# Splitting the cross-attention key exponential, transposes and copies into two PSUM-bank halves

A Trainium2 kernel in raw Bass, reviewed for correctness before it was run.

## The reference

~~~python
import numpy as np
import jax
import jax.numpy as jnp
def _softmax(x, axis=-1):
    return jax.nn.softmax(x, axis=axis)
def _gelu(x):
    return jax.nn.gelu(x, approximate=True)
def _silu(x):
    return jax.nn.silu(x)
def _sigmoid(x):
    return jax.nn.sigmoid(x)
def _layernorm(x, axis=-1, eps=1e-05):
    m = jnp.mean(x, axis=axis, keepdims=True)
    v = jnp.var(x, axis=axis, keepdims=True)
    return (x - m) / jnp.sqrt(v + eps)
def _scatter_add(tgt, idx, src, axis=0):
    return tgt.at[idx].add(src)
def _segment_sum(src, seg, n):
    return jax.ops.segment_sum(src, seg, n)
kernel_name = 'mk_decoder_preln_d1_seqx_r4_62c8fa'
def setup_inputs(seed: int=0):
    np.random.seed(seed)
    _w = jnp.asarray
    def _rec_inputs():
        import jax
        import jax.numpy as jnp
        _rk = jax.random.key(seed)
        x = -0.0003929 + 0.9999 * jax.random.normal(jax.random.fold_in(_rk, 1), (16, 128, 1024), jnp.float32)
        _lenS = 128 - jax.random.randint(jax.random.fold_in(_rk, 7), (16,), 0, max(1, 128 // 4) + 1, jnp.int32)
        _lenS2 = 128 - jax.random.randint(jax.random.fold_in(_rk, 8), (16,), 0, max(1, 128 // 4) + 1, jnp.int32)
        _ctx_4096P = jax.random.normal(jax.random.fold_in(_rk, 11), (16, 16, 1024), jnp.float32)
        _ctx_4096c = jax.random.dirichlet(jax.random.fold_in(_rk, 511), 0.3 * jnp.ones((16,), jnp.float32), (16, 128))
        _ctx_4096t = jnp.einsum('bsk,bkd->bsd', _ctx_4096c, _ctx_4096P)
        _ctx_4096t = _ctx_4096t * jax.lax.rsqrt(jnp.mean(jnp.square(_ctx_4096t)) + 1e-12) * 0.953939
        ctx_4096 = 2.81802e-05 + 1.00001 * (_ctx_4096t + 0.3 * jax.random.normal(jax.random.fold_in(_rk, 611), (16, 128, 1024), jnp.float32))
        return (x, ctx_4096)
    x, ctx_4096 = _rec_inputs()
    def _L0_attn_setup():
        import jax, jax.numpy as jnp
        import numpy as np
        D_MODEL = 1024
        N_HEADS = 32
        HEAD_DIM = D_MODEL // N_HEADS
        CLIP_QKV = 8.0
        ALIBI_BIAS_MAX = 8.0
        LN_EPS = 1e-05
        def _alibi_slopes(n_heads: int, bias_max: float) -> jnp.ndarray:
            next_pow2 = 2 ** int(np.ceil(np.log2(n_heads)))
            m = np.arange(1, next_pow2 + 1, dtype=np.float32) * (bias_max / next_pow2)
            slopes = 1.0 / np.power(2.0, m)
            if next_pow2 != n_heads:
                slopes = np.concatenate([slopes[1::2], slopes[::2]])[:n_heads]
            return jnp.asarray(slopes)
        def _layer_norm(x, w, b):
            mu = jnp.mean(x, axis=-1, keepdims=True)
            var = jnp.mean(jnp.square(x - mu), axis=-1, keepdims=True)
            return (x - mu) * jax.lax.rsqrt(var + LN_EPS) * w + b
        key = jax.random.key(seed)
        ks = jax.random.split(key, 3)
        B, S = (1, 512)
        hidden_states = jax.random.normal(ks[0], (B, S, D_MODEL), dtype=jnp.float32)
        Wqkv = jax.random.normal(ks[1], (3 * D_MODEL, D_MODEL), dtype=jnp.float32) * 0.02
        Wout = jax.random.normal(ks[2], (D_MODEL, D_MODEL), dtype=jnp.float32) * 0.02
        return {'hidden_states': hidden_states, 'Wqkv': Wqkv, 'q_ln_w': jnp.ones((D_MODEL,), jnp.float32), 'q_ln_b': jnp.zeros((D_MODEL,), jnp.float32), 'k_ln_w': jnp.ones((D_MODEL,), jnp.float32), 'k_ln_b': jnp.zeros((D_MODEL,), jnp.float32), 'Wout': Wout}
    _L0_attn_all = _L0_attn_setup()
    _L0_attn_in = {k: v for k, v in _L0_attn_all.items() if k in ('Wqkv', 'q_ln_w', 'q_ln_b', 'k_ln_w', 'k_ln_b', 'Wout')}
    del _L0_attn_all
    def _L0_xattn_setup():
        import jax, jax.numpy as jnp
        import numpy as np
        DIM = 128
        HEADS = 8
        DIM_HEAD = 64
        HIDDEN = HEADS * DIM_HEAD
        SCALE = DIM_HEAD ** (-0.5)
        key = jax.random.key(seed)
        ks = jax.random.split(key, 9)
        b, n = (8, 1024)
        std = 1.0 / np.sqrt(DIM)
        return {'q': jax.random.normal(ks[0], (b, DIM, n), jnp.float32), 'k': jax.random.normal(ks[1], (b, DIM, n), jnp.float32), 'v': jax.random.normal(ks[2], (b, DIM, n), jnp.float32), 'Wq': jax.random.normal(ks[3], (HIDDEN, DIM), jnp.float32) * std, 'Wk': jax.random.normal(ks[4], (HIDDEN, DIM), jnp.float32) * std, 'Wv': jax.random.normal(ks[5], (HIDDEN, DIM), jnp.float32) * std, 'Wo': jax.random.normal(ks[6], (DIM, HIDDEN), jnp.float32) * (1.0 / np.sqrt(HIDDEN)), 'bo': jax.random.normal(ks[7], (DIM,), jnp.float32) * 0.01, 'g': jnp.ones((1, DIM, 1), jnp.float32)}
    _L0_xattn_all = _L0_xattn_setup()
    _L0_xattn_in = {k: v for k, v in _L0_xattn_all.items() if k in ('Wq', 'Wk', 'Wv', 'Wo', 'bo', 'g')}
    del _L0_xattn_all
    def _L0_ffn_setup():
        import jax, jax.numpy as jnp
        import numpy as np
        GROUP = 64
        def dequant_q40(w, s, out_features, in_features):
            msb = w >> 4
            lsb = (w & 15 ^ 8) - 8
            g = jnp.concatenate([msb, lsb], axis=1).reshape(-1, GROUP)
            deq = g.astype(s.dtype) * s[:, None]
            return deq.reshape(out_features, in_features)
        key = jax.random.key(seed)
        ks = jax.random.split(key, 7)
        dim, hidden = (1024, 2752)
        B, S = (2, 512)
        def packed(k, din, dout):
            return jax.random.randint(k, (din * dout // GROUP // 2, GROUP), -128, 128, dtype=jnp.int32)
        def scales(k, din, dout):
            return (jax.random.uniform(k, (din * dout // GROUP,), dtype=jnp.float32) + 0.5) * 0.01
        x = jax.random.normal(ks[0], (B, S, dim), dtype=jnp.float32)
        w1 = packed(ks[1], dim, hidden)
        s1 = scales(ks[2], dim, hidden)
        w2 = packed(ks[3], hidden, dim)
        s2 = scales(ks[4], hidden, dim)
        w3 = packed(ks[5], dim, hidden)
        s3 = scales(ks[6], dim, hidden)
        return {'x': x, 'w1': w1, 's1': s1, 'w2': w2, 's2': s2, 'w3': w3, 's3': s3}
    _L0_ffn_all = _L0_ffn_setup()
    _L0_ffn_in = {k: v for k, v in _L0_ffn_all.items() if k in ('w1', 's1', 'w2', 's2', 'w3', 's3')}
    del _L0_ffn_all
    return {'x': x, 'ctx_4096': ctx_4096, 'L0_attn_Wqkv': _L0_attn_in['Wqkv'], 'L0_attn_q_ln_w': _L0_attn_in['q_ln_w'], 'L0_attn_q_ln_b': _L0_attn_in['q_ln_b'], 'L0_attn_k_ln_w': _L0_attn_in['k_ln_w'], 'L0_attn_k_ln_b': _L0_attn_in['k_ln_b'], 'L0_attn_Wout': _L0_attn_in['Wout'], 'L0_xattn_Wq': _L0_xattn_in['Wq'], 'L0_xattn_Wk': _L0_xattn_in['Wk'], 'L0_xattn_Wv': _L0_xattn_in['Wv'], 'L0_xattn_Wo': _L0_xattn_in['Wo'], 'L0_xattn_bo': _L0_xattn_in['bo'], 'L0_xattn_g': _L0_xattn_in['g'], 'L0_ffn_w1': _L0_ffn_in['w1'], 'L0_ffn_s1': _L0_ffn_in['s1'], 'L0_ffn_w2': _L0_ffn_in['w2'], 'L0_ffn_s2': _L0_ffn_in['s2'], 'L0_ffn_w3': _L0_ffn_in['w3'], 'L0_ffn_s3': _L0_ffn_in['s3']}
def reference(x, ctx_4096, L0_attn_Wqkv, L0_attn_q_ln_w, L0_attn_q_ln_b, L0_attn_k_ln_w, L0_attn_k_ln_b, L0_attn_Wout, L0_xattn_Wq, L0_xattn_Wk, L0_xattn_Wv, L0_xattn_Wo, L0_xattn_bo, L0_xattn_g, L0_ffn_w1, L0_ffn_s1, L0_ffn_w2, L0_ffn_s2, L0_ffn_w3, L0_ffn_s3):
    import jax
    import jax.numpy as jnp
    def _L0_attn_ref(hidden_states, Wqkv, q_ln_w, q_ln_b, k_ln_w, k_ln_b, Wout):
        import jax, jax.numpy as jnp
        import numpy as np
        D_MODEL = 1024
        N_HEADS = 32
        HEAD_DIM = D_MODEL // N_HEADS
        CLIP_QKV = 8.0
        ALIBI_BIAS_MAX = 8.0
        LN_EPS = 1e-05
        def _alibi_slopes(n_heads: int, bias_max: float) -> jnp.ndarray:
            next_pow2 = 2 ** int(np.ceil(np.log2(n_heads)))
            m = np.arange(1, next_pow2 + 1, dtype=np.float32) * (bias_max / next_pow2)
            slopes = 1.0 / np.power(2.0, m)
            if next_pow2 != n_heads:
                slopes = np.concatenate([slopes[1::2], slopes[::2]])[:n_heads]
            return jnp.asarray(slopes)
        def _layer_norm(x, w, b):
            mu = jnp.mean(x, axis=-1, keepdims=True)
            var = jnp.mean(jnp.square(x - mu), axis=-1, keepdims=True)
            return (x - mu) * jax.lax.rsqrt(var + LN_EPS) * w + b
        B, S, _ = hidden_states.shape
        qkv = jnp.einsum('bsd,ed->bse', hidden_states, Wqkv)
        qkv = jnp.clip(qkv, -CLIP_QKV, CLIP_QKV)
        q, k, v = jnp.split(qkv, [D_MODEL, 2 * D_MODEL], axis=-1)
        q = _layer_norm(q, q_ln_w, q_ln_b)
        k = _layer_norm(k, k_ln_w, k_ln_b)
        q = q.reshape(B, S, N_HEADS, HEAD_DIM)
        k = k.reshape(B, S, N_HEADS, HEAD_DIM)
        v = v.reshape(B, S, N_HEADS, HEAD_DIM)
        scale = HEAD_DIM ** (-0.5)
        scores = jnp.einsum('bqhd,bkhd->bhqk', q, k) * scale
        slopes = _alibi_slopes(N_HEADS, ALIBI_BIAS_MAX)
        pos = jnp.arange(S)
        rel = (pos[None, :] - pos[:, None]).astype(jnp.float32)
        scores = scores + slopes[None, :, None, None] * rel[None, None]
        causal = pos[None, :] <= pos[:, None]
        scores = jnp.where(causal[None, None], scores, jnp.float32(-1e+30))
        probs = jax.nn.softmax(scores, axis=-1)
        out = jnp.einsum('bhqk,bkhd->bqhd', probs, v).reshape(B, S, D_MODEL)
        return jnp.einsum('bsd,ed->bse', out, Wout)
    def _L0_xattn_ref(q, k, v, Wq, Wk, Wv, Wo, bo, g):
        import jax, jax.numpy as jnp
        import numpy as np
        DIM = 128
        HEADS = 8
        DIM_HEAD = 64
        HIDDEN = HEADS * DIM_HEAD
        SCALE = DIM_HEAD ** (-0.5)
        b = q.shape[0]
        qh = jnp.einsum('bcn,oc->bon', q, Wq).reshape(b, HEADS, DIM_HEAD, -1)
        kh = jnp.einsum('bcn,oc->bon', k, Wk).reshape(b, HEADS, DIM_HEAD, -1)
        vh = jnp.einsum('bcn,oc->bon', v, Wv).reshape(b, HEADS, DIM_HEAD, -1)
        qh = jax.nn.softmax(qh, axis=-2) * SCALE
        kh = jax.nn.softmax(kh, axis=-1)
        context = jnp.einsum('bhdn,bhen->bhde', kh, vh)
        out = jnp.einsum('bhde,bhdn->bhen', context, qh)
        out = out.reshape(b, HIDDEN, -1)
        out = jnp.einsum('bcn,oc->bon', out, Wo) + bo[None, :, None]
        norm = jnp.maximum(jnp.sqrt(jnp.sum(out * out, axis=1, keepdims=True)), 1e-12)
        return out / norm * g * np.sqrt(DIM)
    def _L0_ffn_ref(x, w1, s1, w2, s2, w3, s3):
        import jax, jax.numpy as jnp
        import numpy as np
        GROUP = 64
        def dequant_q40(w, s, out_features, in_features):
            msb = w >> 4
            lsb = (w & 15 ^ 8) - 8
            g = jnp.concatenate([msb, lsb], axis=1).reshape(-1, GROUP)
            deq = g.astype(s.dtype) * s[:, None]
            return deq.reshape(out_features, in_features)
        dim = x.shape[-1]
        hidden = w1.shape[0] * w1.shape[1] * 2 // dim
        W1 = dequant_q40(w1, s1, hidden, dim)
        W3 = dequant_q40(w3, s3, hidden, dim)
        W2 = dequant_q40(w2, s2, dim, hidden)
        a = jnp.einsum('bsd,hd->bsh', x, W1)
        b = jnp.einsum('bsd,hd->bsh', x, W3)
        h = jax.nn.silu(a) * b
        return jnp.einsum('bsh,dh->bsd', h, W2)
    x = x + _L0_attn_ref(_layernorm(x, axis=-1), L0_attn_Wqkv, L0_attn_q_ln_w, L0_attn_q_ln_b, L0_attn_k_ln_w, L0_attn_k_ln_b, L0_attn_Wout)
    x = x + _L0_xattn_ref(_layernorm(x, axis=-1), ctx_4096, ctx_4096, L0_xattn_Wq, L0_xattn_Wk, L0_xattn_Wv, L0_xattn_Wo, L0_xattn_bo, L0_xattn_g)
    x = x + _L0_ffn_ref(_layernorm(x, axis=-1), L0_ffn_w1, L0_ffn_s1, L0_ffn_w2, L0_ffn_s2, L0_ffn_w3, L0_ffn_s3)
    return x
_drawn_inputs = setup_inputs
def setup_inputs(seed=0):
    import zlib
    import numpy as np
    out = dict(_drawn_inputs(seed))
    spreads = {'L0_attn_q_ln_w': (1.0, 0.2),
     'L0_attn_q_ln_b': (0.0, 0.442),
     'L0_attn_k_ln_w': (1.0, 0.2),
     'L0_attn_k_ln_b': (0.0, 0.8),
     'L0_xattn_g': (1.0, 0.2)}
    factors = {}
    for name, (base, spread) in spreads.items():
        noise = np.random.default_rng([zlib.crc32(name.encode()), seed]).standard_normal(out[name].shape)
        drawn = base * np.exp(spread * noise) if base else spread * noise
        out[name] = jnp.asarray(drawn.astype(out[name].dtype))
    for name, factor in factors.items():
        out[name] = (out[name] * factor).astype(out[name].dtype)
    return out
~~~

## The kernel before

This version passed the check below.

Parts that the change does not touch are left out, as marked.

~~~python
import concourse.bass as bass
from concourse import mybir
from contextlib import ExitStack
F32 = mybir.dt.float32
F32R = mybir.dt.float32r
I32 = mybir.dt.int32
ALU = mybir.AluOpType
ACT = mybir.ActivationFunctionType
AX = mybir.AxisListType
P = 128
NB = 16
D = 1024
KT = D // P
N = 512
HEADS, HD = 32, 32
HG = P // HD
G = HEADS // HG
CLIP = 8.0
EPS = 1e-5
ALIBI_MAX = 8.0
MASKED = -1e30
XO = 512
XD = 64
XT = XO // P
FF = 2752
GROUP = 64
NT = -(-FF // P)
CHUNKS = 4 * D // N
QKV_CHUNKS = 3 * D // N
HALF = NB // 2
SL = HALF * P // N
DIM = P
def flat(ap):
    return ap.rearrange("p a b -> p (a b)")
class LayerNormT:
    def __init__(self, nc, sem, rows, columns, ident, half_neg, hi, lo, stats, moments):
        self.nc, self.rows, self.columns = nc, rows, columns
        self.ident, self.half_neg, self.hi, self.lo = ident, half_neg, hi, lo
# ... lines 39 to 47 left out
    def statistics(self, dve, n, p, rows):
# ... lines 49 to 54 left out
        nc.vector.tensor_scalar(self.moments[:, p, 2:3], self.moments[:, p, 0:1], -1.0, None, ALU.mult)
        nc.vector.tensor_scalar(self.moments[:, p, 3:4], self.moments[:, p, 1:2], EPS, None, ALU.add).then_inc(
            self.moments_done, 1)
    def normalise(self, pool, n, p, rows):
# ... lines 59 to 63 left out
        nc.gpsimd.tensor_scalar(self.rows[:, p, :], rows, self.moments[:, p, 2:3],
                                self.moments[:, p, 4:5], ALU.add, ALU.mult).then_inc(self.normalised, 1)
    def transpose(self, pe, n, p, bank):
        pe.wait_ge(self.normalised, n + 1)
# ... lines 68 to 72 left out
    def high(self, act, n, at, bank):
        act.wait_ge(self.transposed, n + 3)
        self.nc.scalar.activation(self.hi[:, at, :, :], bank, ACT.Copy).then_inc(self.hi_done, 1)
    def low(self, dve, n, at, bank):
        dve.wait_ge(self.hi_done, n + 1)
        self.nc.vector.tensor_tensor(self.lo[:, at, :, :], bank,
                                     self.hi[:, at, :, :].bitcast(F32), ALU.subtract).then_inc(self.lo_done, 1)
def program(nc, x, ctx_kv, w_attn, q_w, q_b, k_w, k_b, wqk, wv, wo, bo, g, w13, s13, w2, s2, shifts, out, qkv, x2, xt, xd, hid):
    top = ExitStack()
    with top:
        def sb(name, shape, dt=F32, where=top):
            return where.enter_context(nc.sbuf_tensor(name, shape, dt))
        def pb(name, shape, where=top):
            return where.enter_context(nc.psum_tensor(name, shape, F32))
        def sem(name):
            return top.enter_context(nc.semaphore(name))
# ... lines 89 to 115 left out
        run_feed_forward(finish_rows)
def constants(nc, sem, ident, half_neg):
    zeroed = sem("ident_zeroed")
    with nc.Block() as block:
        @block.gpsimd
        def _(pool):
            nc.gpsimd.memset(ident[:, :], 0.0).then_inc(zeroed, 1)
            pool.wait_ge(zeroed, 1)
            nc.gpsimd.affine_select(out=ident[:, :], in_=ident[:, :], compare_op=ALU.not_equal, fill=1.0, base=0,
# ... lines 125 to 128 left out
def qkv_phase(nc, sb, pb, sem, holds, ph, x, w_attn, qkv, ident, half_neg, ln_stats, ln_moments, w_hi, w_lo):
    PIECES = KT
    BANKS = 4
# ... lines 132 to 154 left out
    with nc.Block() as block:
# ... lines 156 to 185 left out
        def _(act):
            def high(c, r, dst):
                act.wait_ge(w_in[r % 2], (c * (PIECES // 2) + r // 2 + 1) * 16)
                nc.scalar.activation(dst[:, r, :], stage[:, r % 2, :], ACT.Copy).then_inc(w_hi_done, 1)
            act.sem_inc(stored, 16)
            for r in range(PIECES // 2):
# ... lines 192 to 205 left out
        def _(dve):
# ... lines 207 to 234 left out
            chunks(dve, chunk)
        @block.tensor
        def _(pe):
            pe.sem_inc(clipped, BANKS)
# ... lines 239 to 253 left out
def product(nc, out, pairs):
    for n, (left, right) in enumerate(pairs):
        last = nc.tensor.matmul(out, left, right, start=n == 0, stop=n == len(pairs) - 1)
    return last
def attention_phase(nc, sb, pb, sem, holds, ph, x, ctx_kv, w_attn, qkv, x2, xt, q_w, q_b, k_w, k_b, wqk, wv, wo, bo, g,
                    ident, half_neg, w_hi, w_lo, enter):
    hold_dve, hold_pool = holds
    enter_sync, enter_gpsimd, enter_scalar, enter_vector = enter
    bias = sb("alibi", [P, HEADS, P], F32, ph)
    kD = sb("kD", [P, G, HG, P], F32, ph)
    kT = sb("kT", [P, KT, XO], F32, ph)
    qkT = sb("qkT", [P, 2, KT, P], F32, ph)
    qk_in = sb("qk_in", [P, 2, D], F32, ph)
    SR = 3
# ... lines 268 to 270 left out
    wv_sb = sb("wv_sb", [P, XO], F32, ph)
    wo_sb = sb("wo_sb", [P, XT, P], F32, ph)
    cT = sb("cT", [P, XT, P], F32, ph)
    x1 = sb("x1", [P, D], F32, ph)
    wq_sb = sb("wqk_sb", [P, 2, XO], F32, ph)
    v_in = sb("v_in", [P, D], F32, ph)
    xn = sb("xn", [P, D], F32, ph)
    kE = sb("kE", [P, D], F32, ph)
    z = sb("z", [P, XT, P], F32, ph)
    qr = sb("qr", [P, SR, XO], F32, ph)
    qT = sb("qT", [P, XT, D], F32, ph)
    res = sb("res", [P, D], F32, ph)
    with ExitStack() as over:
        oT_hi = sb("oT_hi", [P, KT, P], F32R, over)
        oT_lo = sb("oT_lo", [P, KT, P], F32R, over)
    x2n = sb("x2n", [P, D], F32, ph)
    x2t = sb("x2t", [P, KT, P], F32, ph)
    rel = sb("rel", [P, P], F32, ph)
    ones = sb("ones", [P, P], F32, ph)
    affine = sb("affine", [P, 4, KT], F32, ph)
    bo_sb = sb("bo_sb", [P, 1], F32, ph)
    g_sb = sb("g_sb", [P, 1], F32, ph)
    qk_stats = sb("qk_stats", [P, 2, 12], F32, ph)
    qk_mom = sb("qk_mom", [P, 2, 5], F32, ph)
    neg_max = sb("neg_max", [P, G, HG], F32, ph)
    row_sum = sb("row_sum", [P, G, HG], F32, ph)
    row_rec = sb("row_rec", [P, G, HG], F32, ph)
    x2_st = sb("x2_st", [P, 12], F32, ph)
    x2_mo = sb("x2_mo", [P, 5], F32, ph)
    x1_stats = sb("x1_stats", [P, 12], F32, ph)
    x1_mom = sb("x1_mom", [P, 5], F32, ph)
    kneg = sb("kneg", [P, XT], F32, ph)
    ksum = sb("ksum", [P, XT], F32, ph)
    krec = sb("krec", [P, 2, XT], F32, ph)
    q_max = sb("q_max", [P, KT, 8], F32, ph)
    q_sum = sb("q_sum", [P, KT, 8], F32, ph)
    q_rec = sb("q_rec", [P, KT, 8], F32, ph)
    n_sq = sb("n_sq", [P, 2, KT], F32, ph)
    neg8 = sb("neg8", [P, KT], F32, ph)
    ctxT = qk_in[:, 1, :].rearrange("p (a b) -> p a b", a=KT)
    mT = qk_in[:, 0, 0:XO]
    y = v_in
    y_sq = kE
    bank_s = pb("bank_s", [P, N], ph)
    bank_q = pb("bank_q", [P, N], ph)
    bank_p = pb("bank_p", [P, HG, P], ph)
    bank_d = pb("bank_d", [P, XT, P], ph)
    pair_o = pb("pair_o", [P, 2 * N], ph)
    pair_k = pb("pair_k", [P, 2 * N], ph)
    norm_banks = [bank_q[:, :], flat(bank_d[:, :, :])]
    turn4 = [bank_s[:, :].rearrange("p (a b) -> p a b", a=4), bank_q[:, :].rearrange("p (a b) -> p a b", a=4),
             bank_p[:, :, :], bank_d[:, :, :]]
    names = ("qk_loaded v_loaded x_loaded ctx_loaded stored setup_in distances powers filled slopes masked gain w_in w_hi_done w_lo_done "
             "qk_stats qk_aggr qk_mom qk_rstd qk_norm a_done a_out kd_out c_done c_out "
             "s_done s_biased s_max s_exp s_rec s_norm p_done p_out o_done o_hi o_lo "
             "q_done q_maxed q_subbed q_exped q_summed q_recced q_normed d_done d_out "
             "k_done k_maxed k_exped kt_done kt_out k_recced m_done m_out b_done b_out z_done z_out "
             "x_done x1_done x1_stats x1_aggr x1_mom x1_rstd x1_norm copied "
             "y_done y_out y_squared y_gained n_done n_clamped n_pow r_done y_scaled fin "
             "x2_stats x2_aggr x2_mom x2_rstd x2_norm x2_turned x2_copied xt_stored").split()
    s = {n: sem("a_" + n) for n in names}
    STEPS = 12
# ... lines 333 to 339 left out
    W_PIECES = KT // 2
    def w_stage(n):
        return kT[:, 2 * n:2 * n + 2, :]
    def transpose_qk(pe, b):
        pe.wait_ge(s["qk_norm"], b + 1)
        for n in (2, 3, 0, 1):
            for j in range(4):
                last = nc.tensor.transpose(turn4[n][:, j, :], qk_in[:, n // 2, (n % 2 * 4 + j) * P:(n % 2 * 4 + j + 1) * P],
                                           ident[:, :])
            if n % 2:
                last.then_inc(s["a_done"], 1)
    def norm_qk_affine(act, b):
        for i in (1, 0):
            act.wait_ge(s["a_done"], 2 * b + 2 - i)
            for k in range(KT):
                last = nc.scalar.activation(qkT[:, i, k, :], turn4[2 * i + k // 4][:, k % 4, :], ACT.Identity,
                                            scale=affine[:, 2 * i, k:k + 1], bias=affine[:, 2 * i + 1, k:k + 1])
            last.then_inc(s["a_out"], 1)
    def transpose_context(pe, b):
        pe.wait_ge(s["ctx_loaded"], (b + 1) * 16)
        for k in range(KT):
            last = nc.tensor.transpose(pair_k[:, k * P:(k + 1) * P], ctx_in[:, k * P:(k + 1) * P], ident[:, :])
        last.then_inc(s["c_done"], 1)
    def context_out(act, b):
        act.wait_ge(s["c_done"], b + 1)
        nc.scalar.activation(qk_in[:, 1, :], pair_k[:, :], ACT.Copy).then_inc(s["c_out"], 1)
    def qk_statistics(dve, b):
        dve.wait_ge(s["qk_loaded"], (b + 1) * 16)
# ... lines 368 to 377 left out
        nc.vector.tensor_scalar(qk_mom[:, :, 2], qk_mom[:, :, 0], -1.0, None, ALU.mult)
        nc.vector.tensor_scalar(qk_mom[:, :, 3], qk_mom[:, :, 1], EPS, None, ALU.add).then_inc(s["qk_mom"], 1)
    def normalise_qk(pool, b):
        pool.wait_ge(s["qk_mom"], b + 1)
# ... lines 382 to 384 left out
        for i in range(2):
            last = nc.gpsimd.tensor_scalar(qk_in[:, i, :], qk_in[:, i, :], qk_mom[:, i, 2:3], qk_mom[:, i, 4:5],
                                           ALU.add, ALU.mult)
        last.then_inc(s["qk_norm"], 1)
    def key_blocks(dve, b):
# ... lines 390 to 394 left out
    def bias_scores(dve, b, t):
        dve.wait_ge(s["s_done"], b * G + t + 1)
        nc.vector.scalar_tensor_tensor(flat(sc[:, t % SR, :, :]), bank_s[:, :], float(HD) ** -0.5,
                                       flat(bias[:, t * HG:(t + 1) * HG, :]), ALU.mult, ALU.add).then_inc(
            s["s_biased"], 1)
    def maxima(dve, b, t):
# ... lines 401 to 403 left out
    def post_statistics(dve, b):
# ... lines 405 to 411 left out
        nc.vector.tensor_scalar(x2_mo[:, 2:3], x2_mo[:, 0:1], -1.0, None, ALU.mult)
        nc.vector.tensor_scalar(x2_mo[:, 3:4], x2_mo[:, 1:2], EPS, None, ALU.add).then_inc(s["x2_mom"], 1)
    def post_normalise(pool, b, projected):
        pool.wait_ge(s["x2_mom"], b - 1)
# ... lines 416 to 418 left out
        hold_pool()
        nc.gpsimd.tensor_scalar(x2n[:, :], res[:, :], x2_mo[:, 2:3], x2_mo[:, 4:5], ALU.add, ALU.mult).then_inc(
            s["x2_norm"], 1)
    def post_turn(pe, b, bank):
        pe.wait_ge(s["x2_norm"], b - 1)
        for k in range(KT):
            last = nc.tensor.transpose(bank[:, k * P:(k + 1) * P], ln_columns(x2n[:, :], k), ident[:, :])
        last.then_inc(s["x2_turned"], 1)
    def post_copy(act, b, bank):
        act.wait_ge(s["x2_turned"], b - 1)
        nc.scalar.activation(flat(x2t[:, :, :]), bank, ACT.Copy).then_inc(s["x2_copied"], 1)
    def post_store(sp, b):
        sp.wait_ge(s["x2_copied"], b - 1)
        sp.dma_start(xt[b - 2, :, :, :], x2t[:, :, :]).then_inc(s["xt_stored"], 16)
    def turn_sync(sp, b, own, cross, ahead, post):
# ... lines 434 to 437 left out
            sp.wait_ge(s["copied"], c + 1)
            sp.dma_start(x1[:, :], x[b, :, :]).then_inc(s["x_loaded"], 16)
        if ahead:
            sp.wait_ge(s["k_done"], (b + 1) * XT)
            sp.dma_start(ctx_in[:, :], ctx_kv[b + 1, :, :]).then_inc(s["ctx_loaded"], 16)
            sp.wait_ge(s["b_done"], b + 1)
            sp.dma_start(qk_in[:, :, :], qkv[b + 1, :, 0:2 * D].rearrange("p (a d) -> p a d", a=2)).then_inc(
                s["qk_loaded"], 16)
            sp.wait_ge(s["o_done"], b + 1)
        if own and not ahead:
            sp.wait_ge(s["b_done"], NB)
            sp.wait_ge(s["xt_stored"], HALF * 16)
            enter_sync(sp)
        if cross:
            sp.wait_ge(s["fin"], c + 1)
        if ahead:
            sp.dma_start(v_in[:, :], qkv[b + 1, :, 2 * D:3 * D]).then_inc(s["v_loaded"], 16)
        if cross:
            sp.dma_start(x2[c, :, :], res[:, :]).then_inc(s["stored"], 16)
    def turn_tensor(pe, b, own, cross, ahead, post):
        c = b - 1
        for t in range(STEPS):
            if post and t == 4:
                if own:
                    pe.wait_ge(s["kt_out"], b * XT + 2)
                post_turn(pe, b, pair_k)
            n = t - 2
            if own and 0 <= n < G:
                pe.wait_ge(s["s_norm"], b * G + n + 1)
                if n:
                    pe.wait_ge(s["p_out"], b * G + n)
                for j in range(HG):
                    last = nc.tensor.transpose(bank_p[:, j, :], sc[:, n % SR, j, :], ident[:, :])
                last.then_inc(s["p_done"], 1)
            if own and t < G:
                if t == 0:
                    pe.wait_ge(s["a_out"], 2 * b + 2)
                    pe.wait_ge(s["kd_out"], b + 1)
                else:
                    pe.wait_ge(s["s_biased"], b * G + t)
                nc.tensor.matmul(bank_s[:, :], qkT[:, 0, t, :], flat(kD[:, t, :, :]), start=True,
                                 stop=True).then_inc(s["s_done"], 1)
            n = t - 2
            if cross and 0 <= n < KT:
                if n % 4 == 0:
                    pe.wait_ge(s["x1_norm"], 2 * c + n // 4 + 1)
                if n:
                    pe.wait_ge(s["q_subbed"], c * KT + n)
                else:
                    pe.wait_ge(s["y_scaled"], b)
                nc.tensor.matmul(bank_q[:, :], xn[:, n * P:(n + 1) * P], wq_sb[:, 0, :], start=True,
                                 stop=True).then_inc(s["q_done"], 1)
            n = t - 3
            if own and 0 <= n < G:
                if n == 0:
                    pe.wait_ge(s["v_loaded"], (b + 1) * 16)
                if n == G // 2:
                    pe.wait_ge(s["m_out"], b * XT + 2)
                pe.wait_ge(s["p_out"], b * G + n + 1)
                for j in range(HG):
                    h = n * HG + j
                    last = nc.tensor.matmul(pair_o[j * HD:(j + 1) * HD, n * P:(n + 1) * P], v_in[:, h * HD:(h + 1) * HD],
                                            probT[:, n % 2, j, :], start=True, stop=True)
                if n == G - 1:
                    last.then_inc(s["o_done"], 1)
            if own and (i := k_tile(t)) is not None:
                if i == 0:
                    pe.wait_ge(s["c_out"], b + 1)
                else:
                    pe.wait_ge(s["kt_out"], b * XT + i)
                if post and i == 2:
                    pe.wait_ge(s["x2_copied"], b - 1)
                for e in range(2):
                    last = nc.tensor.matmul(pair_k[:, e * N:(e + 1) * N], wq_sb[:, 1, i * P:(i + 1) * P],
                                            ctx_in[:, e * N:(e + 1) * N], start=True, stop=True)
                last.then_inc(s["k_done"], 1)
            if own and (i := kt_tile(t)) is not None:
                pe.wait_ge(s["k_exped"], b * XT + i + 1)
                for k in range(KT):
                    last = nc.tensor.transpose(pair_k[:, k * P:(k + 1) * P], kE[:, k * P:(k + 1) * P], ident[:, :])
                last.then_inc(s["kt_done"], 1)
            if own and (i := m_tile(t)) is not None:
                if cross and i == 0:
                    pe.wait_ge(s["x1_done"], 2 * b)
                pe.wait_ge(s["kt_out"], b * XT + i + 1)
                if i == 2:
                    pe.wait_ge(s["s_biased"], (b + 1) * G)
                elif i:
                    pe.wait_ge(s["m_out"], b * XT + i)
                for k in range(KT):
                    last = nc.tensor.matmul(m_room[i], ctxT[:, k, :], kT[:, k, i * P:(i + 1) * P], start=k == 0,
                                            stop=k == KT - 1)
                last.then_inc(s["m_done"], 1)
            n = t - 4
            if cross and 0 <= n < KT:
                pe.wait_ge(s["q_normed"], c * KT + n + 1)
                if n:
                    pe.wait_ge(s["d_out"], c * KT + n)
                for j in range(XT):
                    last = nc.tensor.transpose(bank_d[:, j, :], qr[:, n % SR, j * P:(j + 1) * P], ident[:, :])
                last.then_inc(s["d_done"], 1)
            if own and t == STEPS - 2:
                pe.wait_ge(s["m_out"], (b + 1) * XT)
                for j in range(XT):
                    last = nc.tensor.matmul(pair_k[:, j * P:(j + 1) * P], wv_sb[:, j * P:(j + 1) * P],
                                            mT[:, j * P:(j + 1) * P], start=True, stop=True)
                last.then_inc(s["b_done"], 1)
            if own and t == STEPS - 1:
                pe.wait_ge(s["b_out"], b + 1)
                for j in range(XT):
                    last = nc.tensor.matmul(pair_k[:, N + j * P:N + (j + 1) * P], cT[:, j, :], wo_sb[:, j, :],
                                            start=True, stop=True)
                last.then_inc(s["z_done"], 1)
        if cross:
# ... lines 552 to 554 left out
            for e, bank in enumerate((bank_s, bank_q)):
                for j in range(XT):
                    last = nc.tensor.matmul(bank[:, :], z[:, j, :], qT[:, j, e * N:(e + 1) * N], start=j == 0,
                                            stop=j == XT - 1)
            last.then_inc(s["y_done"], 1)
        def project(e):
# ... lines 561 to 573 left out
        if cross:
            pe.wait_ge(s["y_squared"], c + 1)
            for k in range(KT):
                last = nc.tensor.matmul(pair_k[:, k:k + 1], y_sq[:, k * P:(k + 1) * P], ones[:, 0:1],
                                        start=True, stop=True)
            last.then_inc(s["n_done"], 1)
# ... lines 580 to 588 left out
        if cross:
# ... lines 590 to 592 left out
            for k in range(KT):
                last = nc.tensor.transpose(norm_banks[k // 4][:, k % 4 * P:(k % 4 + 1) * P],
                                           n_sq[:, 1, k:k + 1].to_broadcast([P, P]), ident[:, :])
            last.then_inc(s["r_done"], 1)
    def turn_scalar(act, b, own, cross, ahead, post):
        c = b - 1
        for t in range(STEPS):
            if post and t == 4:
                post_copy(act, b, pair_k[:, :])
            n = t - 2
            if own and 0 <= n < G:
                act.wait_ge(s["p_done"], b * G + n + 1)
                nc.scalar.activation(probT[:, n % 2, :, :], bank_p[:, :, :], ACT.Copy).then_inc(s["p_out"], 1)
            if own and t < G:
                act.wait_ge(s["s_max"], b * G + t + 1)
                for j in range(HG):
                    last = nc.scalar.activation(sc[:, t % SR, j, :], sc[:, t % SR, j, :], ACT.Exp,
                                                bias=neg_max[:, t, j:j + 1], accum_out=row_sum[:, t, j:j + 1])
                last.then_inc(s["s_exp"], 1)
            n = t - 2
            if cross and 0 <= n < KT:
                act.wait_ge(s["q_subbed"], c * KT + n + 1)
                nc.scalar.activation(qr[:, n % SR, :], qr[:, n % SR, :], ACT.Exp).then_inc(s["q_exped"], 1)
            n = t - 4
            if cross and 0 <= n < KT:
                act.wait_ge(s["d_done"], c * KT + n + 1)
                nc.scalar.activation(qT[:, :, n * P:(n + 1) * P], bank_d[:, :, :], ACT.Copy).then_inc(s["d_out"], 1)
            if own and (i := kt_tile(t)) is not None:
                act.wait_ge(s["kt_done"], b * XT + i + 1)
                nc.scalar.activation(kT[:, :, i * P:(i + 1) * P], pair_k[:, :].rearrange("p (a b) -> p a b", a=KT),
                                     ACT.Copy).then_inc(s["kt_out"], 1)
            if own and (i := k_tile(t)) is not None:
                act.wait_ge(s["k_maxed"], b * XT + i + 1)
                nc.scalar.activation(kE[:, :], pair_k[:, :], ACT.Exp, bias=kneg[:, i:i + 1],
                                     accum_out=ksum[:, i:i + 1]).then_inc(s["k_exped"], 1)
            if own and t == STEPS - 2:
                act.wait_ge(s["o_done"], b + 1)
                nc.scalar.activation(flat(oT_hi[:, :, :]), pair_o[:, :], ACT.Copy).then_inc(s["o_hi"], 1)
        if not own:
            act.wait_ge(s["x_done"], 2 * NB)
            enter_scalar(act, 0)
        if cross:
            act.wait_ge(s["y_done"], c + 1)
            for e, bank in enumerate((bank_s, bank_q)):
                last = nc.scalar.activation(y[:, e * N:(e + 1) * N], bank[:, :], ACT.Identity, bias=bo_sb[:, 0:1])
            last.then_inc(s["y_out"], 1)
            act.wait_ge(s["y_out"], c + 1)
            nc.scalar.activation(y_sq[:, :], y[:, :], ACT.Square).then_inc(s["y_squared"], 1)
            act.wait_ge(s["y_squared"], c + 1)
            nc.scalar.activation(y[:, :], y[:, :], ACT.Copy, scale=g_sb[:, 0:1]).then_inc(s["y_gained"], 1)
        if not own:
            enter_scalar(act, 1)
        if ahead:
            norm_qk_affine(act, b + 1)
            context_out(act, b + 1)
    def turn_gpsimd(pool, b, own, cross, ahead, post):
        c = b - 1
        for t in range(STEPS):
            if post and t == 3:
# ... lines 652 to 658 left out
            if cross and t == 6:
                pool.wait_ge(s["stored"], (c + 1) * 16)
                hold_pool(2)
                nc.gpsimd.tensor_scalar(res[:, :], x1[:, :], 1.0, 0.0, ALU.mult, ALU.add).then_inc(s["copied"], 1)
            n = t - 3
            if cross and 0 <= n < KT:
# ... lines 665 to 675 left out
        if own:
# ... lines 677 to 682 left out
            for e in range(2):
                nc.gpsimd.tensor_scalar(xn[:, e * N:(e + 1) * N], x1[:, e * N:(e + 1) * N], x1_mom[:, 2:3],
                                        x1_mom[:, 4:5], ALU.add, ALU.mult).then_inc(s["x1_norm"], 1)
        if cross:
            pool.wait_ge(s["copied"], c + 1)
            pool.wait_ge(s["y_scaled"], c + 2)
            nc.gpsimd.tensor_tensor(res[:, :], y[:, :], res[:, :], ALU.add).then_inc(s["fin"], 1)
    def turn_vector(dve, b, own, cross, ahead, post):
        c = b - 1
        for t in range(STEPS):
# ... lines 693 to 695 left out
            if cross and 0 <= n < KT:
                dve.wait_ge(s["q_exped"], c * KT + n + 1)
                nc.vector.tensor_reduce(q_sum[:, n, :], qr[:, n % SR, :].rearrange("p (h d) -> p h d", d=XD), AX.X,
                                        ALU.add).then_inc(s["q_summed"], 1)
            if own and 0 < t < G:
                bias_scores(dve, b, t)
            n = t - 3
            if cross and 0 <= n < KT:
                dve.wait_ge(s["q_summed"], c * KT + n + 1)
                nc.vector.reciprocal(q_rec[:, n, :], q_sum[:, n, :]).then_inc(s["q_recced"], 1)
            if own and 0 < t < G:
                maxima(dve, b, t)
# ... lines 708 to 714 left out
                                        bank_q[:, :].rearrange("p (h d) -> p h d", d=XD),
                                        q_max[:, n, :].unsqueeze(2).to_broadcast([P, 8, XD]),
                                        ALU.subtract).then_inc(s["q_subbed"], 1)
            if own and (i := k_tile(t)) is not None:
                dve.wait_ge(s["k_done"], b * XT + i + 1)
                nc.vector.tensor_reduce(kneg[:, i:i + 1], pair_k[:, :], AX.X, ALU.max, negate=True).then_inc(
                    s["k_maxed"], 1)
            if own and (i := m_tile(t)) is not None:
                dve.wait_ge(s["m_done"], b * XT + i + 1)
                nc.vector.tensor_copy(mT[:, i * P:(i + 1) * P], m_room[i]).then_inc(s["m_out"], 1)
            if own and t < G:
                dve.wait_ge(s["s_exp"], b * G + t + 1)
                nc.vector.reciprocal(row_rec[:, t, :], row_sum[:, t, :]).then_inc(s["s_rec"], 1)
        if own:
            dve.wait_ge(s["b_done"], b + 1)
            for j in range(2):
                at = slice(j * XD, (j + 1) * XD)
                last = nc.vector.tensor_copy(cT[at, :, at], pair_k[at, 0:N].rearrange("p (a b) -> p a b", a=XT)[:, :, at])
            last.then_inc(s["b_out"], 1)
            dve.wait_ge(s["o_hi"], b + 1)
            if post:
                dve.wait_ge(s["xt_stored"], (b - 1) * 16)
            nc.vector.tensor_tensor(flat(oT_lo[:, :, :]), pair_o[:, :], flat(oT_hi[:, :, :].bitcast(F32)),
                                    ALU.subtract).then_inc(s["o_lo"], 1)
            dve.wait_ge(s["k_exped"], (b + 1) * XT)
            nc.vector.reciprocal(krec[:, 0, :], ksum[:, :]).then_inc(s["k_recced"], 1)
            dve.wait_ge(s["k_recced"], 2 * b + 1)
            nc.vector.tensor_scalar(krec[:, 1, :], krec[:, 0, :], float(XD) ** -0.5, None, ALU.mult).then_inc(
                s["k_recced"], 1)
            if ahead:
                qk_statistics(dve, b + 1)
            dve.wait_ge(s["k_recced"], 2 * (b + 1))
            dve.wait_ge(s["z_done"], b + 1)
            if cross:
                dve.wait_ge(s["y_done"], c + 1)
            for j in range(XT):
                last = nc.vector.tensor_scalar(z[:, j, :], pair_k[:, N + j * P:N + (j + 1) * P], krec[:, 1, j:j + 1], None,
                                               ALU.mult)
            last.then_inc(s["z_out"], 1)
            if not ahead:
                enter_vector(dve, 0)
            dve.wait_ge(s["x_loaded"], (b + 1) * 16)
        def residual(e):
            dve.wait_ge(s["x_done"], 2 * b + e + 1)
            nc.vector.tensor_tensor(x1[:, e * N:(e + 1) * N], pair_o[:, e * N:(e + 1) * N],
                                    x1[:, e * N:(e + 1) * N], ALU.add).then_inc(s["x1_done"], 1)
            dve.wait_ge(s["x1_done"], 2 * b + e + 1)
            return nc.vector.bn_stats(x1_stats[:, 6 * e:6 * e + 6], x1[:, e * N:(e + 1) * N])
        if own:
            residual(0)
            if not ahead:
                enter_vector(dve, 1)
        if not own:
            dve.wait_ge(s["x_done"], 2 * NB)
            enter_vector(dve, 3)
        if cross:
            dve.wait_ge(s["n_done"], c + 1)
            nc.vector.tensor_scalar(n_sq[:, 0, :], pair_k[:, 0:KT], 1e-24, None, ALU.max).then_inc(s["n_clamped"], 1)
        if own and not ahead:
            enter_vector(dve, 2)
# ... lines 775 to 778 left out
        if own:
# ... lines 780 to 784 left out
            nc.vector.tensor_scalar(x1_mom[:, 2:3], x1_mom[:, 0:1], -1.0, None, ALU.mult)
            nc.vector.tensor_scalar(x1_mom[:, 3:4], x1_mom[:, 1:2], EPS, None, ALU.add).then_inc(s["x1_mom"], 1)
        if cross:
            dve.wait_ge(s["y_gained"], c + 1)
# ... lines 789 to 804 left out
    with nc.Block() as block:
# ... lines 806 to 824 left out
        def _(pool):
# ... lines 826 to 833 left out
            pool.wait_ge(s["slopes"], 1)
            nc.gpsimd.affine_select(out=bias[:, :, :], in_=bias[:, :, :], compare_op=ALU.is_ge, fill=MASKED, base=0,
                                    pattern=[[0, HEADS], [-1, P]], channel_multiplier=1).then_inc(s["masked"], 1)
            turns(pool, turn_gpsimd)
        @block.scalar
        def _(act):
# ... lines 840 to 843 left out
            for n in range(W_PIECES):
                nc.scalar.activation(w_hi[1][:, 2 * n:2 * n + 2, :], w_stage(n), ACT.Copy).then_inc(s["w_hi_done"], 1)
            turns(act, turn_scalar)
        @block.vector
        def _(dve):
# ... lines 849 to 851 left out
            for h in range(HEADS):
                slope = 0.5 ** ((h + 1) * ALIBI_MAX / HEADS)
                last = nc.vector.tensor_scalar(bias[:, h, :], rel[:, :], slope, None, ALU.mult)
            last.then_inc(s["slopes"], 1)
            dve.wait_ge(s["setup_in"], 9 * 16)
# ... lines 857 to 892 left out
RING = 10
RING2 = 8
OPS = 7
SETS = 4
def feed_forward(nc, place, pb, sem, shift, w13, s13, w2, s2, shifts, x2, xt, xd, hid, out):
    HK = KT // 2
    KB = 1024
# ... lines 900 to 936 left out
    RAW_ROWS = (128, 128, 192, 128)
    w1_in, w3_in, s13_in, h_in = [[sem(f"f_{n}{i}") for i in range(2)] for n in ("w1_in", "w3_in", "s13_in", "h_in")]
    w2_in = [sem(f"f_w2_in{i}") for i in range(4)]
    LAST_UNITS = FF - (NT - 1) * P
    WHOLE = NT - 1
    TILES = 2 * NT
# ... lines 943 to 972 left out
    PAIRS = (4, 8, 12, 16)
# ... lines 974 to 1042 left out
    def left_sums(pool, v):
# ... lines 1044 to 1047 left out
        if v >= 1:
            old = v - 2 if merged(v - 1) else v - 1
            pool.wait_ge(s["w_lo"], base(old) + S4 + 1)
        nc.gpsimd.tensor_tensor(sums[:, 0, :], w[1][:, 0:N], w[1][:, N:D], ALU.add).then_inc(s["summed"], 1)
        pool.wait_ge(s["summed"], n + 1)
        nc.gpsimd.tensor_tensor(sums[:, 1, :], sums[:, 0, :], w[0][:, 0:N], ALU.subtract).then_inc(s["summed"], 1)
# ... lines 1054 to 1056 left out
    def left_high(act, v, j):
# ... lines 1058 to 1063 left out
        if room_for(v, j):
            act.wait_ge(s["ab_done"], room_for(v, j))
        nc.scalar.activation(ring_hi[:, slot(v, j), :], source(v, j), ACT.Copy).then_inc(s["w_hi"], 1)
    def left_low(dve, v, j):
        dve.wait_ge(s["w_hi"], base(v) + j + 1)
# ... lines 1069 to 1087 left out
    def right_high(act, hf, n):
# ... lines 1089 to 1114 left out
        nc.scalar.activation(flat(op[0][:, :, :, :].rearrange("p a b c -> p a (b c)")), raw[:, at, :],
                             ACT.Copy).then_inc(s["x_hi"], 1)
    def right_low(dve, hf, n):
        op, at = [(b11[hf], R11), (t1, 0), (t2, 1), (b21, R21), (b22, R22), (t3, R12), (t4, R11)][n]
# ... lines 1119 to 1159 left out
    def run(finish):
        finish_sync, finished, finish_gpsimd, finish_scalar, finish_vector, finish_tensor = finish
        with nc.Block() as block:
# ... lines 1163 to 1291 left out
            def _(pool):
# ... lines 1293 to 1311 left out
                def set_sums(m):
# ... lines 1313 to 1316 left out
                    else:
                        pool.wait_ge(s["h_lo"], OPS * m)
                    nc.gpsimd.tensor_tensor(s1, raw_left(m, 1, 0), raw_left(m, 1, 1), ALU.add).then_inc(s["h_sum"], 1)
                    pool.wait_ge(s["h_sum"], 4 * m + 1)
                    nc.gpsimd.tensor_tensor(s2_, s1, raw_left(m, 0, 0), ALU.subtract).then_inc(s["h_sum"], 1)
# ... lines 1322 to 1348 left out
            def _(act):
                def snap(u, n):
                    act.wait_ge(s["ab_done"], base(u) + 2 * n + 1)
                    if n == 0 and u >= 2:
                        act.wait_ge(h_stored[u % 2], stored_before(u - 1, u % 2))
                    nc.scalar.activation(ends[u % 2][:, n, :], chain[u % 2], ACT.Copy).then_inc(s["snapped"], 1)
                def silu(u, n):
                    e = ends[u % 2][:, n, :]
# ... lines 1357 to 1365 left out
                def w2_high(q, j):
# ... lines 1367 to 1372 left out
                    else:
                        act.wait_ge(s["ab_done"], base(TILES - 1))
                        if j == A22:
                            act.wait_ge(s["w_lo"], base(TILES))
                    nc.scalar.activation(op2[j][0][:, 0:inner(q) // 2, :], right_source2(q, j), ACT.Copy).then_inc(
                        s["r2_hi"], 1)
                def set_high(m, j):
# ... lines 1380 to 1388 left out
                    else:
                        act.wait_ge(s["ab_done"], base(TILES) - 1)
                    nc.scalar.activation(wide(ring2[:, slot2(m, j), 0, :], m), source2(m, j), ACT.Copy).then_inc(
                        s["h_hi"], 1)
                for u in range(TILES):
# ... lines 1394 to 1464 left out
            def _(dve):
                def combine(u, n, end, other):
                    e = ends[u % 2][:, end, :]
                    nc.vector.tensor_tensor(e, e, other, ALU.add).then_inc(s["combined"], 1)
                def gate(u):
                    dve.wait_ge(s["gated"], 2 * u + 1)
# ... lines 1471 to 1501 left out
                def w2_low(q, j):
                    dve.wait_ge(s["r2_hi"], OPS * q + j + 1)
                    hi, lo = [v[:, 0:inner(q) // 2, :] for v in op2[j]]
                    nc.vector.tensor_tensor(lo, right_source2(q, j), hi.bitcast(F32), ALU.subtract).then_inc(
                        s["r2_lo"], 1)
                def add(m, j, pair):
                    row, par = target(j)
                    t = m % SETS * SETS + 2 * row + pair
# ... lines 1510 to 1513 left out
                    dve.wait_ge(s["y_done"], number(m, j, pair) + 1)
                    nc.vector.tensor_tensor(columns(t, par), bank2(m, j, pair), columns(t, par), ALU.add).then_inc(
                        s["added"], 1)
                for u in range(TILES):
# ... lines 1518 to 1724 left out
def kernel(**inputs):
# ... lines 1726 to 1745 left out
    for name, value in laid_out.items():
        value = np.ascontiguousarray(value)
        arrays[f"in_{name}"] = value
        args.append(nc.dram_tensor(f"in_{name}", value.shape, mybir.dt.from_np(value.dtype),
                                   kind="ExternalInput").ap())
    out = nc.dram_tensor("out_0", (NB, P, D), F32, kind="ExternalOutput").ap()
    qkv = nc.dram_tensor("qkv", (NB, P, 3 * D), F32).ap()
    x2 = nc.dram_tensor("x2", (NB, P, D), F32).ap()
    xt = nc.dram_tensor("xt", (NB, P, KT, P), F32).ap()
    xd = nc.dram_tensor("xd", (SETS, P, 4, N), F32).ap()
    hid = nc.dram_tensor("hid", (NT, P, NB * P), F32).ap()
# ... lines 1757 to 1760 left out
~~~

## The change

The key path of the cross-attention runs in one two-bank PSUM pair: projection, row maximum, exponential, transposes back into the pair, then a copy to `kT`. The change cuts the exponential, transposes and copy into halves of 512 columns, one bank each. TensorE can then transpose the first half while ScalarE is still on the second, and the next projection can start on a bank as soon as it has been copied out. Each half has its own row sum in `ksum`, and VectorE adds the two sums before taking the reciprocal.

~~~diff
--- before.py
+++ after.py
@@ -299,9 +299,9 @@
     x2_mo = sb("x2_mo", [P, 5], F32, ph)
     x1_stats = sb("x1_stats", [P, 12], F32, ph)
     x1_mom = sb("x1_mom", [P, 5], F32, ph)
     kneg = sb("kneg", [P, XT], F32, ph)
-    ksum = sb("ksum", [P, XT], F32, ph)
+    ksum = sb("ksum", [P, 2, XT], F32, ph)
     krec = sb("krec", [P, 2, XT], F32, ph)
     q_max = sb("q_max", [P, KT, 8], F32, ph)
     q_sum = sb("q_sum", [P, KT, 8], F32, ph)
     q_rec = sb("q_rec", [P, KT, 8], F32, ph)
@@ -458,9 +458,9 @@
         c = b - 1
         for t in range(STEPS):
             if post and t == 4:
                 if own:
-                    pe.wait_ge(s["kt_out"], b * XT + 2)
+                    pe.wait_ge(s["kt_out"], 2 * (b * XT + 2))
                 post_turn(pe, b, pair_k)
             n = t - 2
             if own and 0 <= n < G:
                 pe.wait_ge(s["s_norm"], b * G + n + 1)
@@ -502,25 +502,26 @@
                     last.then_inc(s["o_done"], 1)
             if own and (i := k_tile(t)) is not None:
                 if i == 0:
                     pe.wait_ge(s["c_out"], b + 1)
-                else:
-                    pe.wait_ge(s["kt_out"], b * XT + i)
                 if post and i == 2:
                     pe.wait_ge(s["x2_copied"], b - 1)
                 for e in range(2):
+                    if i:
+                        pe.wait_ge(s["kt_out"], 2 * (b * XT + i) - 1 + e)
                     last = nc.tensor.matmul(pair_k[:, e * N:(e + 1) * N], wq_sb[:, 1, i * P:(i + 1) * P],
                                             ctx_in[:, e * N:(e + 1) * N], start=True, stop=True)
                 last.then_inc(s["k_done"], 1)
             if own and (i := kt_tile(t)) is not None:
-                pe.wait_ge(s["k_exped"], b * XT + i + 1)
-                for k in range(KT):
-                    last = nc.tensor.transpose(pair_k[:, k * P:(k + 1) * P], kE[:, k * P:(k + 1) * P], ident[:, :])
-                last.then_inc(s["kt_done"], 1)
+                for e in range(2):
+                    pe.wait_ge(s["k_exped"], 2 * (b * XT + i) + e + 1)
+                    for k in range(e * KT // 2, (e + 1) * KT // 2):
+                        last = nc.tensor.transpose(pair_k[:, k * P:(k + 1) * P], kE[:, k * P:(k + 1) * P], ident[:, :])
+                    last.then_inc(s["kt_done"], 1)
             if own and (i := m_tile(t)) is not None:
                 if cross and i == 0:
                     pe.wait_ge(s["x1_done"], 2 * b)
-                pe.wait_ge(s["kt_out"], b * XT + i + 1)
+                pe.wait_ge(s["kt_out"], 2 * (b * XT + i + 1))
                 if i == 2:
                     pe.wait_ge(s["s_biased"], (b + 1) * G)
                 elif i:
                     pe.wait_ge(s["m_out"], b * XT + i)
@@ -617,15 +618,18 @@
             if cross and 0 <= n < KT:
                 act.wait_ge(s["d_done"], c * KT + n + 1)
                 nc.scalar.activation(qT[:, :, n * P:(n + 1) * P], bank_d[:, :, :], ACT.Copy).then_inc(s["d_out"], 1)
             if own and (i := kt_tile(t)) is not None:
-                act.wait_ge(s["kt_done"], b * XT + i + 1)
-                nc.scalar.activation(kT[:, :, i * P:(i + 1) * P], pair_k[:, :].rearrange("p (a b) -> p a b", a=KT),
-                                     ACT.Copy).then_inc(s["kt_out"], 1)
+                for e in range(2):
+                    act.wait_ge(s["kt_done"], 2 * (b * XT + i) + e + 1)
+                    nc.scalar.activation(kT[:, e * KT // 2:(e + 1) * KT // 2, i * P:(i + 1) * P],
+                                         pair_k[:, e * N:(e + 1) * N].rearrange("p (a b) -> p a b", a=KT // 2),
+                                         ACT.Copy).then_inc(s["kt_out"], 1)
             if own and (i := k_tile(t)) is not None:
                 act.wait_ge(s["k_maxed"], b * XT + i + 1)
-                nc.scalar.activation(kE[:, :], pair_k[:, :], ACT.Exp, bias=kneg[:, i:i + 1],
-                                     accum_out=ksum[:, i:i + 1]).then_inc(s["k_exped"], 1)
+                for e in range(2):
+                    nc.scalar.activation(kE[:, e * N:(e + 1) * N], pair_k[:, e * N:(e + 1) * N], ACT.Exp,
+                                         bias=kneg[:, i:i + 1], accum_out=ksum[:, e, i:i + 1]).then_inc(s["k_exped"], 1)
             if own and t == STEPS - 2:
                 act.wait_ge(s["o_done"], b + 1)
                 nc.scalar.activation(flat(oT_hi[:, :, :]), pair_o[:, :], ACT.Copy).then_inc(s["o_hi"], 1)
         if not own:
@@ -735,16 +739,18 @@
             if post:
                 dve.wait_ge(s["xt_stored"], (b - 1) * 16)
             nc.vector.tensor_tensor(flat(oT_lo[:, :, :]), pair_o[:, :], flat(oT_hi[:, :, :].bitcast(F32)),
                                     ALU.subtract).then_inc(s["o_lo"], 1)
-            dve.wait_ge(s["k_exped"], (b + 1) * XT)
-            nc.vector.reciprocal(krec[:, 0, :], ksum[:, :]).then_inc(s["k_recced"], 1)
-            dve.wait_ge(s["k_recced"], 2 * b + 1)
+            dve.wait_ge(s["k_exped"], 2 * (b + 1) * XT)
+            nc.vector.tensor_tensor(krec[:, 1, :], ksum[:, 0, :], ksum[:, 1, :], ALU.add).then_inc(s["k_recced"], 1)
+            dve.wait_ge(s["k_recced"], 3 * b + 1)
+            nc.vector.reciprocal(krec[:, 0, :], krec[:, 1, :]).then_inc(s["k_recced"], 1)
+            dve.wait_ge(s["k_recced"], 3 * b + 2)
             nc.vector.tensor_scalar(krec[:, 1, :], krec[:, 0, :], float(XD) ** -0.5, None, ALU.mult).then_inc(
                 s["k_recced"], 1)
             if ahead:
                 qk_statistics(dve, b + 1)
-            dve.wait_ge(s["k_recced"], 2 * (b + 1))
+            dve.wait_ge(s["k_recced"], 3 * (b + 1))
             dve.wait_ge(s["z_done"], b + 1)
             if cross:
                 dve.wait_ge(s["y_done"], c + 1)
             for j in range(XT):
~~~

## The check

The check is the build for the chip, then a run in the instruction-level simulator with its race detector on. The run must end, and the outputs must be finite and agree with the reference within bounds. The ways it can end:

A. it passes
B. a data race: two accesses to the same memory (SBUF, PSUM or DRAM) that nothing orders, a PSUM bank conflict among them
C. a semaphore race: a wait that different increments can meet, or an increment or clear that is not ordered with a wait and can change what the wait sees
D. deadlock or hang: instructions wait on each other for ever, whether the build finds the cycle, the simulator stops, or the run times out
E. NaN or inf turns up in an output or on the way
F. wrong values: finite, but they differ from the reference by more than the check allows
G. a read of memory that was never written or still holds another tile's data, or an access out of bounds
H. the build refuses the kernel: no space, an operand or instruction that the hardware rules do not allow, or a check of the builder such as low-precision accumulation
I. the chip stops the program with an error

## The review, before the run

**Counts.** There are four key tiles per turn and 16 own turns. `k_exped`, `kt_done` and `kt_out` now rise by 2 per tile, 8 per turn. Each has a single producing engine, in ascending tile order, so no wait can be met by a foreign increment.
- PE before transposes: `2 * (b * XT + i) + e + 1` is exactly half e of tile i. ACT's wait on `kt_done` uses the same formula.
- PE before projection i: `2 * (b * XT + i) - 1 + e`. For b=0, i=1 this gives 1 then 2, the first and second copies of tile 0.
- `post_turn`: `2 * (b * XT + 2)` means both halves of tiles 0 and 1.
- The m product: `2 * (b * XT + i + 1)` means both halves of tile i, needed because it contracts over all eight k.
- DVE: `2 * (b + 1) * XT` is 8 per turn, all exponentials.
- `k_recced`: three increments per turn, with waits at 3b+1, 3b+2 and 3(b+1).

`k_done` and `k_maxed` keep one increment per tile, so `turn_sync`'s `(b + 1) * XT` still holds.

**PSUM `pair_k`.** It is 1024 fp32 wide, so half e is exactly one 2 KiB bank; the eight banks are filled by four singles and two pairs. The Trainium skill's PSUM page makes simultaneous access a fault per bank and quadrant.
- Transposes of half 0 write bank 0 while ACT's second exponential reads bank 1.
- The copy of half 0 reads bank 0 while PE transposes into bank 1.
- The next projection writes bank 0 while ACT copies bank 1.

Each same-bank pair has a wait. DVE's maximum reads both banks, but ACT waits for `k_maxed` before either exponential, and PE waits for `k_exped`, so DVE is ordered transitively. The `post` turn fills the pair only after four half copies; projection 2 waits for `x2_copied`. The `b_done` matmuls follow `m_out`, which follows every copy.

**SBUF `kE`.** The second exponential writes columns 512 to 1023 while PE reads 0 to 511, so they are disjoint. Overwriting for the next tile needs `k_maxed`, which follows `k_done`, which PE raises after the old transposes. The `y_sq` alias is written after `y_done`, later in PE's order.

**SBUF `kT`.** A later turn's copy follows PE's newer transposes, hence the older m products.

**`ksum`, `krec`.** Each exponential writes its own column `ksum[:, e, i:i+1]`, so neither accumulator output overwrites the other. The sum lands in `krec[:, 1, :]`, the reciprocal in row 0, and the scaled value in row 1 again, with a wait between each. The previous turn's `z` reads of row 1 are earlier on the same engine, and `residual` waits on a later DVE increment (`x1_done`) before that row is rewritten. ACT rewrites `ksum` only after the next turn's `k_maxed`, which DVE issues after the add.

**Deadlock.** ACT issues both exponentials with no wait between them. PE's half transposes need only those; ACT's half copies need only transposes PE has already reached. PE's wait on the second copy depends on nothing PE has yet to issue.

**Shapes and numerics.** `e * KT // 2` gives 0 and 4, with ends 4 and 8. The copy is [128, 4, 128] on both sides. The same maximum biases both halves, so the sums add directly. All operands are fp32 starting at partition 0.

**Least trust.** The elided lines deserve the least trust: a stale wait on `kt_out` or `k_exped` there would now be too weak. The visible consumers cover every use the data flow needs, and the other users of `pair_k` go through `m_out`, `b_out` or `z_out`. `ksum` also grows by 16 bytes in a heavily filled SBUF. The visible tensors come to about 143 KiB, plus the shared weight buffers, so the margin is small but probably larger than that.

Chances: A 88%, B 4%, C 1%, D 2%, E 0.5%, F 1.5%, G 0.5%, H 2%, I 0.5%.

Forecast: A

## The result

The version passed the check. It also gave the right result on a Trainium2 chip.

## Which parts matter

Each of these was run through the same check:

- the change without its part at lines 515 to 522 (from `pe.wait_ge(s["k_exped"], b * XT + i + 1)`) of the kernel before: failed with a data race ("RaceCondition: Single-core race (core 0) / READ(kE) without proper synchronization with prior op WRITE(kE) which is Activation instruction #99, but this READ is only synchronized with Activation instructions through #98. / Prior Instruction I-3823 : ACT Activation out=[dt.float32@kE_set+512:[[1024, 128], [1, 512]], dt.float32@ksum_set+4:[[8, 128], [1, 1]]] in=[dt.float32@pair_k_set+512:[[1024, 128], [1, 512]], dt.float32@kneg_set:[[4, 128], [1, 1]], 1, 0] func=ActivationFunctionType.Exp  update:S[a_k_exped]++1")
- the change without its part at lines 621 to 627 (from `act.wait_ge(s["kt_done"], b * XT + i + 1)`) of the kernel before: was refused by the build ("AssertionError: activation accum_out must be a scalar (free_size=1), got 4 /   line 841, in attention_phase: @block.scalar /   line 849, in _: turns(act, turn_scalar)")
- the change without its part at lines 739 to 746 (from `dve.wait_ge(s["k_exped"], (b + 1) * XT)`) of the kernel before: was refused by the build ("AssertionError: reciprocal free size mismatch: AP[0] has 4 elements per partition, AP[1] has 8 elements per partition /   line 851, in attention_phase: @block.vector /   line 873, in _: turns(dve, turn_vector)")

## Why

The split holds because every printed wait on a semaphore that now rises twice per tile was recounted in halves, and half e of `pair_k` is exactly one PSUM bank (512 fp32).

**Exponential to transposes, through `kE`.** ACT raises `k_exped` twice per tile. PE waits for `2 * (b * XT + i) + e + 1` before the transposes of half e: for b=0, i=0 that is 1, then 2.

The run without the part from line 515 decides this place. There PE kept `b * XT + i + 1`, which is 1 for the first tile, so the first half's increment meets it while the transposes read all of `kE`. The report names the unordered write as `kE_set+512` with accumulator `ksum_set+4`. In a [2, 4] `ksum`, offset 4 is e=1, i=0, the second half of a turn's first tile.

That version also kept one `kt_done` increment per tile, against ACT's two waits, and the old `kt_out` wait of the m product. The race was reported first; what those would have done alone is not run.

**Copy to next projection, through `pair_k`.** PE waits for `2 * (b * XT + i) - 1 + e`. For b=0, i=1 these are 1 and 2, one per copied bank. A value one lower would let the projection overwrite a bank that ACT is still copying (not run).

`kE` is closed too: PE raises `k_done` after the old transposes. The second copy of tile i comes after all its transposes, and tile i+1's exponentials come after `k_maxed`, which follows that projection.

**m product.** It contracts over all eight k, so it needs both copies: `2 * (b * XT + i + 1)`. The old value at b=0, i=0 would be met by the first copy alone, though there the waits of projection 1, earlier on PE, already cover both copies (not run alone).

**`post_turn`.** It overwrites all of `pair_k` and waits for `2 * (b * XT + 2)`. At b=2 that is 20: 16 from two turns plus four half copies. The old value, 10, would already have been met (not run).

**Row sums.** Each half writes its own scalar, `accum_out=ksum[:, e, i:i+1]`. The run without the ACT part kept `ksum[:, i:i+1]`, which on the 3-D tensor selects four elements at i=0, and the build refused it. The run without the DVE part was refused because `ksum[:, :]` now holds eight elements against `krec`'s four. Both refusals come from shape, so they say nothing about the waits in those parts.

**`krec`.** Row 1 holds the sum, then the scaled reciprocal. The waits at `3 * b + 1` and `3 * b + 2` order add, reciprocal and scaling. The Trainium skill's VectorE page says that the pipeline drain does not make a same-engine read after write safe, so these waits have a purpose. Dropping one is not run.

**Not settled.** No run isolates the changed waits of the projection, the m product, `post_turn` or `k_exped` on DVE. The last may be redundant: DVE has already waited for `b_done`, which follows every m product and so every exponential. The text does not show how much time the split saves.

## On a chip

This version also gave the right result on a Trainium2 chip, so the main question a simulator pass leaves is answered for that run. What remains open is other timings: TensorE and ScalarE can now work on the two banks of `pair_k` at the same time, and the Trainium skill's PSUM page makes a same-bank, same-quadrant overlap an error but lets different banks run clean. That they stay on different banks rests on the code's half boundaries and waits; nothing shown gives a speed on the chip.

## The review in hindsight

The forecast was right. The deciding step was recounting every visible wait on `k_exped`, `kt_done` and `kt_out` at two increments per tile, then pairing each half with its own bank. The PE wait it described as "exactly half e of tile i" is one that the first run with a part left out shows to matter: the old formula there raced on the second half of `kE`.

It also named the right risk in general, that a stale wait would be too weak after the increments doubled. It placed that risk in the left-out lines, which the pass now bears out as consistent.

The figure "The visible tensors come to about 143 KiB" takes more than the printed declarations, which add to about 129 KiB per partition if `oT_hi` and `oT_lo` share space with `x2n` and `x2t`. It is reached if `sc`, `probT` and `ctx_in`, whose declarations are left out, are sized from their uses at 6, 4 and 4 KiB. The build accepted the allocation, so nothing turned on it.

## What to carry to other kernels

When an instruction that raises a semaphore is split in two and each half raises it, recompute every wait on that semaphore. An old threshold can then be met too early, for the first tile by the first half alone, and the run above showed that as a race on the second half.
When a scratch tensor gains a dimension, check every old slice of it: here `ksum[:, i:i+1]` at i=0 and `ksum[:, :]` came to select 4 and 8 elements instead of 1 and 4.
Cut PSUM work at bank boundaries if two engines are to overlap on it, and keep a wait for each bank.
